# A change to a kernel

A Trainium2 kernel in raw Bass. Each change is traced through the code before it is run; then its result is given, and at the end why.

## The inputs

From the reference program:

~~~python
kernel_name = 'mk_adaln_d1_jaxref_r8_71baa8'
_drawn_inputs = setup_inputs
def setup_inputs(seed: int=0):
    np.random.seed(seed)
    _w = jnp.asarray
    def _L0_attn_setup():
        import jax, jax.numpy as jnp
        import numpy as np
        HIDDEN = 256
        KEY = 256
        EPS = 1e-05
        key = jax.random.key(seed)
        k1, k2, k3 = jax.random.split(key, 3)
        B, S = (4, 256)
        x = jax.random.normal(k1, (B, S, HIDDEN), dtype=jnp.float32)
        bq = 1.0 / np.sqrt(HIDDEN)
        qkv = jax.random.uniform(k2, (HIDDEN, KEY * 3), minval=-bq, maxval=bq, dtype=jnp.float32)
        bo = 1.0 / np.sqrt(KEY)
        o_proj = jax.random.uniform(k3, (KEY, HIDDEN), minval=-bo, maxval=bo, dtype=jnp.float32)
        gamma = jnp.ones((HIDDEN,), dtype=jnp.float32)
        beta = jnp.zeros((HIDDEN,), dtype=jnp.float32)
        return {'x': x, 'qkv': qkv, 'o_proj': o_proj, 'gamma': gamma, 'beta': beta}
    _L0_attn_in = _L0_attn_setup()
    def _L0_ffn_setup():
        import jax, jax.numpy as jnp
        import numpy as np
        TOP_K = 4
        key = jax.random.key(seed)
        ks = jax.random.split(key, 8)
        B, S, D, E, H, HS = (2, 256, 256, 16, 128, 512)
        scaled = lambda k, shape, fan: jax.random.normal(k, shape, jnp.float32) * fan ** (-0.5)
        return {'x': jax.random.normal(ks[0], (B, S, D), jnp.float32), 'w_router': scaled(ks[1], (D, E), D), 'we1': scaled(ks[2], (E, D, H), D), 'we3': scaled(ks[3], (E, D, H), D), 'we2': scaled(ks[4], (E, H, D), H), 'ws1': scaled(ks[5], (D, HS), D), 'ws3': scaled(ks[6], (D, HS), D), 'ws2': scaled(ks[7], (HS, D), HS)}
    _L0_ffn_in = _L0_ffn_setup()
    _L0_c = _w((lambda *s: np.random.randn(*s).astype(np.float32) * 0.05)(2, 256))
    _L0_wmod = _w((lambda *s: np.random.randn(*s).astype(np.float32) * 0.05)(256, 6 * 256) * 256 ** (-0.5))
    _d = {'L0_attn_x': _L0_attn_in['x'], 'L0_attn_qkv': _L0_attn_in['qkv'], 'L0_attn_o_proj': _L0_attn_in['o_proj'], 'L0_attn_gamma': _L0_attn_in['gamma'], 'L0_attn_beta': _L0_attn_in['beta'], 'L0_ffn_w_router': _L0_ffn_in['w_router'], 'L0_ffn_we1': _L0_ffn_in['we1'], 'L0_ffn_we3': _L0_ffn_in['we3'], 'L0_ffn_we2': _L0_ffn_in['we2'], 'L0_ffn_ws1': _L0_ffn_in['ws1'], 'L0_ffn_ws3': _L0_ffn_in['ws3'], 'L0_ffn_ws2': _L0_ffn_in['ws2'], 'L0_c': _L0_c, 'L0_wmod': _L0_wmod}
    _x0 = _d['L0_attn_x']
    _d['L0_attn_x'] = jax.random.normal(jax.random.fold_in(jax.random.key(seed), 1), (2, 1024, 256), dtype=_x0.dtype)
    del _x0
    return _d
def setup_inputs(seed=0):
    import zlib
    import numpy as np
    out = dict(_drawn_inputs(seed))
    spreads = {'L0_attn_gamma': (1.0, 0.6), 'L0_attn_beta': (0.0, 0.8)}
    factors = {'L0_attn_qkv': 5.127,
     'L0_attn_o_proj': 5.288,
     'L0_ffn_w_router': 3.585,
     'L0_ffn_we1': 3.366,
     'L0_ffn_we3': 3.273,
     'L0_ffn_we2': 3.227,
     'L0_ffn_ws1': 7.321,
     'L0_ffn_ws3': 6.899,
     'L0_ffn_ws2': 6.845}
    for name, (base, spread) in spreads.items():
        noise = np.random.default_rng([zlib.crc32(name.encode()), seed]).standard_normal(out[name].shape)
        drawn = base * np.exp(spread * noise) if base else spread * noise
        out[name] = jnp.asarray(drawn.astype(out[name].dtype))
    for name, factor in factors.items():
        out[name] = (out[name] * factor).astype(out[name].dtype)
    return out
~~~

## The kernel

This version passes the check below. Parts that the changes do not touch are left out, as marked.

~~~python
from contextlib import ExitStack
import concourse.bass as bass
from concourse import mybir
F32 = mybir.dt.float32
F32R = mybir.dt.float32r
I32 = mybir.dt.int32
U32 = mybir.dt.uint32
ALU = mybir.AluOpType
ACT = mybir.ActivationFunctionType
AX = mybir.AxisListType
PE_ENGINE, SP_ENGINE, DVE_ENGINE = mybir.EngineType.PE, mybir.EngineType.SP, mybir.EngineType.DVE
P = 128
D = 256
DC = D // P
B, S = 2, 1024
T = B * S
NT = S // P
TILES = B * NT
# ... lines 19 to 39 left out
KEY_SLOTS = NT + 2
# ... lines 41 to 64 left out
def slot_of(t):
    return t if t < KEY_SLOTS else t - KEY_SLOTS
def key_runs(first, end):
    runs = []
    for t in range(first, end):
        if runs and slot_of(t) == runs[-1][1] + runs[-1][2]:
            runs[-1][2] += 1
        else:
            runs.append([t - first, slot_of(t), 1])
    return runs
def units_of(t):
    row, i = divmod(t, NT)
    first = row * UNITS + (i if i < BT else BT + 2 * (i - BT))
    return [(first + n // BT, n, min(BT, i + 1 - n)) for n in range(0, i + 1, BT)]
UNITS = BT + 2 * (NT - BT)
PT_RING = 3
def tile_of_unit(u):
    row, v = divmod(u, UNITS)
    return row * NT + (v if v < BT else BT + (v - BT) // 2)
NG = TILES // BT
SENDS = {9: 4, 10: 4, 11: 4, 12: 4, 13: 4, 14: 4, 15: 4, 16: 4}
RANKED_AT = (7, 11, 15)
RESIDUAL_BY_VECTOR = 12
def norms_of(s):
    if s < 0:
        ahead = [[(n, t)] for n, t in ((1, s + 5), (2, s + 4)) if t >= 0]
        return ahead[::-1] if s == -3 else ahead
    later = ((1, s + 4), (2, s + 3)) if s > 0 else ()
    group = [(n, t) for n, t in (*later, (3, s - 2)) if 0 <= t < TILES]
    return [group] if group else []
POWERS = {}
for _group in (g for s in range(FIRST, LAST + 2) for g in norms_of(s)):
    _count = len(set(POWERS.values())) + 1
    for _norm in _group:
        POWERS[_norm] = _count
# ... lines 100 to 105 stand in the diff
    ctx = ExitStack()
    with ctx:
        def sem(name):
            return ctx.enter_context(nc.semaphore(name))
        ORIGIN = (nc.sbuf_base + 31) // 32 * 32
        A, Bq, C, X1, HR = 0, 15360, 32768, 40960, 45056
        MISC = 49664
        free = [MISC]
        def at(name, where, shape, dt=F32):
            return nc.alloc_sbuf_tensor_at(name, list(shape), dt, offset=ORIGIN + 4 * where)
        def sb(name, shape, dt=F32):
            n = 1
            for m in shape[1:]:
                n *= m
            where = free[0]
            free[0] += (n + 7) // 8 * 8
            return at(name, where, shape, dt)
        w_raw_s = at("w_raw_shared", A, [P, SH, WX])
        w_lo_s = at("w_lo_shared", A, [P, SH, WX], F32R)
        w_hi_s = at("w_hi_shared", A + 3072, [P, SH, WX], F32R)
        w_raw_r = at("w_raw_routed", A + 6144, [P, E, WX])
        w_lo_r = at("w_lo_routed", A + 6144, [P, E, WX], F32R)
        qkv_sb = at("qkv_sb", A, [P, DC, 3 * D])
        o_sb = at("o_sb", A + 1536, [P, DC, D])
        wmod_sb = at("wmod_sb", A + 2048, [P, DC, 6 * D])
        wT_sb = at("wT_sb", A + 5120, [P, 3, DC, D])
        x_in = at("x_in", A + 6656, [P, 4, D])
        h = at("h", A + 7680, [P, 2, D])
        xn = at("xn", A + 8192, [P, 2, D])
        xf = at("xf", A + 8704, [P, 2, DC, P])
# ... lines 136 to 166 left out
        x1 = at("x1", X1, [P, TILES, D])
# ... lines 168 to 187 left out
        earlier = sb("earlier", [P, P])
# ... lines 189 to 219 left out
        picked = sb("picked", [P, BT, E])
        cw = sb("cw", [P, BT, E])
        in_group = sb("in_group", [P, E, 1])
        reset_e = sb("reset_e", [P, BT, E])
        need = sb("need", [P, BT, 1])
        total = sb("total", [P, BT, 1])
        over = at("over", free[0], [P, E, E])
        matched = sb("matched", [P, TOPK, BT * E])
        tv = sb("tv", [P, 10])
        spare = sb("spare", [P, NTL])
        places = sb("places", [1, 2 * NTL + NTL], I32)
        assert ORIGIN + 4 * free[0] <= nc.sbuf_usable_end, (ORIGIN + 4 * free[0], nc.sbuf_usable_end)
        def r_part(at_, n):
            return rpool[:, at_:at_ + n]
        KS = KEY_SLOTS * P
        V_HI, Q_HI, V_LO, Q_LO = 0, KEY_SLOTS * D, KEY_SLOTS * D + 2 * D, 2 * KEY_SLOTS * D + 2 * D
        v_hi = r_part(V_HI, KEY_SLOTS * D).rearrange("p (t d) -> p t d", d=D)
        v_lo = r_part(V_LO, KEY_SLOTS * D).rearrange("p (t d) -> p t d", d=D)
        qT_hi = r_part(Q_HI, 2 * D).rearrange("p (s c t) -> p s c t", s=2, c=DC)
        qT_lo = r_part(Q_LO, 2 * D).rearrange("p (s c t) -> p s c t", s=2, c=DC)
        xnT_hi = r_part(6144, DC * KS).rearrange("p (c t) -> p c t", c=DC)
        xnT_lo = r_part(8704, DC * KS).rearrange("p (c t) -> p c t", c=DC)
        pT_hi = r_part(11264, 1536).rearrange("p (u k) -> p u k", k=BANK)
        pT_lo = r_part(12800, 1536).rearrange("p (u k) -> p u k", k=BANK)
        wqk_hi = r_part(14336, 512).rearrange("p (c d) -> p c d", c=DC)
        wqk_lo = r_part(14848, 512).rearrange("p (c d) -> p c d", c=DC)
        wvo_hi = r_part(15360, 1024).rearrange("p (b c d) -> p b c d", b=B, c=DC)
        wvo_lo = r_part(16384, 1024).rearrange("p (b c d) -> p b c d", b=B, c=DC)
        def vq(v0, q0, t):
# ... lines 249 to 254 stand in the diff
            return ps[:, 2 * (t % 2):2 * (t % 2) + 2, :].rearrange("p b n -> p (b n)")[:, 0:(t % NT + 1) * P]
        def pv_out(t):
            if t == TILES - 1:
                return ps[:, Y1, 0:D]
            return ps[:, 2 * (t % 2) + 1, 0:D]
        LG_AT, RANK_AT, COUNT_AT = D, D + 4 * E, D + 8 * E
        def pv_side(t, at_, n):
            bank = Y1 if t == TILES - 1 else 2 * (t % 2) + 1
            return ps[:, bank, at_:at_ + n]
        s_ld_c, s_ld_cols, s_ld_qkv, s_ld_o, s_ld_wr = (sem(n) for n in (
            "ld_c", "ld_cols", "ld_qkv", "ld_o", "ld_wr"))
        s_ld_wmod = [sem(f"ld_wmod{n}") for n in range(3)]
        s_ld_s, s_ld_w = sem("ld_w_shared"), [sem(f"ld_w{n}") for n in range(len(LOADS))]
        s_x = [sem(f"x_loaded{n}") for n in range(4)]
        s_out = sem("out_stored")
        s_const, s_ones, s_siluc, s_silub, s_gt, s_wt_mm, s_wt_a, s_wt_d = (sem(n) for n in (
            "const", "ones", "siluc", "silub", "gate_chain", "wT_mm", "wT_act", "wT_dve"))
        s_mod1_mm, s_ga_mm, s_cols_mm, s_gb_mm = (sem(n) for n in (
            "mod1_mm", "gate_a_mm", "mod_cols_mm", "gate_b_mm"))
        s_mod1, s_ga_raw, s_ga, s_cols, s_gb_raw = (sem(n) for n in (
            "mod1", "gate_a_raw", "gate_a", "mod_cols", "gate_b_raw"))
        s_gb = sem("gate_b")
        s_table, s_eps = sem("act_table"), sem("eps")
        s_constr, s_wqk_mm, s_wvo_mm, s_wvo_raw, s_wvf = (sem(n) for n in (
            "const_r", "wqk_mm", "wvo_mm", "wvo_raw", "wvo_gated"))
        s_wqk_hi, s_wqk_lo, s_wvo_hi, s_wvo_lo = (sem(n) for n in ("wqk_hi", "wqk_lo", "wvo_hi", "wvo_lo"))
        tl = {n: sem("t_" + n) for n in (
            "bn1", "stat1", "u", "h", "bn2", "stat2", "xlo", "negmax", "vqlo", "ptlo", "rinv", "x1", "bn3", "stat3",
            "hlo",
            "shift2", "shift3", "rmul", "resid", "z2", "h2row", "lg",
# ... lines 285 to 290 stand in the diff
            if t >= 0:
                eng.wait_ge(tl[stage_], t + 1)
        s_rt, s_shifted, s_rexp, s_lg_mm, s_rank_read = (sem(n) for n in (
            "router_chain", "shifted", "router_exp", "last_logits_mm", "rank_read"))
        s_chosen, s_carry, s_rank_mm, s_slots, s_tv, s_places_mm, s_places = (sem(n) for n in (
            "chosen", "carry", "rank_mm", "slots", "tile_values", "places_mm", "places"))
        s_empty, s_regions, s_ones2 = sem("empty_row"), sem("empty_regions"), sem("router_const")
        s_sent = sem("rows_sent")
        s_whi_s, s_wlo_s, s_whi_r, s_wlo_r = (sem(n) for n in (
            "w_hi_shared", "w_lo_shared", "w_hi_routed", "w_lo_routed"))
        s_ab, s_y, s_silu, s_g, s_gated, s_shared = (sem(n) for n in (
            "gate_up_mm", "down_mm", "silu", "g", "shared_gated", "shared_added"))
        s_xs = [sem(f"xs_loaded{n}") for n in range(RING)]
        s_own, s_kept = sem("own_places_loaded"), sem("ends_kept")
        s_back = [sem(f"y_sent{n}") for n in range(RING)]
        s_rxT, s_rxhi, s_rxlo, s_rgu, s_rsilu, s_rg, s_rgT, s_rghi, s_rglo, s_rdown, s_ry = (sem("r_" + n) for n in (
            "xT", "xhi", "xlo", "gate_up", "silu", "g", "gT", "ghi", "glo", "down", "y"))
        s_yin = [[sem(f"y_in{k}_{b}") for b in range(NB)] for k in (1, 2, 3)]
        s_mark_const, s_marks = sem("mark_const"), sem("marks")
        s_sum, s_scaled, s_done = sem("sums"), sem("rows_scaled"), sem("tiles_done")
        x_t = x.rearrange("b (i p) d -> b i p d", p=P)
        out_t = out.rearrange("b (i p) d -> (b i) p d", p=P)
        def load_routed(eng, first, end, sem_):
            for c in range(DC):
                rows = slice(c * P, (c + 1) * P)
                for w, to in ((we1, w1_at(c)), (we3, w3_at(c))):
                    eng.dma_start(w_raw_r[:, first:end, to:to + H],
                                  w[first:end, rows, :].rearrange("e p h -> p e h")).then_inc(sem_, 16)
            eng.dma_start(w_raw_r[:, first:end, W2:WX], we2[first:end].rearrange("e p d -> p e d")).then_inc(sem_, 16)
        def rows_of(n):
# ... lines 321 to 332 left out
        def _(sp):
            with nc.allow_non_contiguous_dma(reason="small column loads"):
                sp.dma_start(cols[:, 2:2 + B, :], c_in.rearrange("b (c p) -> p b c", p=P)).then_inc(s_ld_c, 16)
            def token_tile(t):
                done(sp, "resid", t - 4)
                sp.dma_start(x_in[:, t % 4, :], x_t[t // NT, t % NT]).then_inc(s_x[t % 4], 16)
# ... lines 339 to 415 left out
            for b in range(NB - 1):
                sp.wait_ge(s_done, b + 1)
                for t in range(b * BT, (b + 1) * BT):
                    sp.dma_start(out_t[t], x1[:, t, :]).then_inc(s_out, 16)
            for i in range(2):
                sp.wait_ge(s_done, NB + i)
                for t in range((2 * NB - 2 + i) * BT // 2, (2 * NB - 1 + i) * BT // 2):
                    sp.dma_start(out_t[t], x1[:, t, :]).then_inc(s_out, 16)
# ... lines 424 to 427 left out
        def _(pool):
# ... lines 429 to 472 left out
            def mean_shift(n, t):
                j = place_of(n, t)
                inverted(pool, n, t)
                nc.gpsimd.tensor_scalar(shift[:, n - 1, t % 4:t % 4 + 1], mv[:, n - 1, j, 0:1],
                                        rstd[:, n - 1, j:j + 1], -1.0, ALU.mult, ALU.mult
                                        ).then_inc(tl[f"shift{n}"], 1)
            def residual(t):
                done(pool, "h", t)
                if t % NT == 0:
                    pool.wait_ge(s_ga, t // NT + 1)
                nc.gpsimd.tensor_tensor(x1[:, t, :], h[:, t % 2, :], mod_a[:, t // NT, 2 * D:3 * D], ALU.mult
                                        ).then_inc(tl["rmul"], 1)
                done(pool, "rmul", t)
                nc.gpsimd.tensor_tensor(x1[:, t, :], x1[:, t, :], x_in[:, t % 4, :], ALU.add
                                        ).then_inc(tl["resid"], 1)
# ... lines 488 to 515 left out
            done(pool, "scores", TILES - 1)
# ... lines 517 to 530 left out
        def _(act):
# ... lines 532 to 550 left out
            nc.scalar.activation(ident_r[:], ident[:], ACT.Copy).then_inc(s_constr, 1)
            nc.scalar.activation(mask_r[:], mask_raw[:], ACT.Copy).then_inc(s_constr, 1)
            act.wait_ge(s_wt_mm, 1)
            nc.scalar.activation(wT_sb[:, 0, :, :], ps[:, 6, :].rearrange("p (k c) -> p k c", k=DC), ACT.Copy
                                 ).then_inc(s_wt_a, 1)
            act.wait_ge(s_wt_mm, 3)
            nc.scalar.activation(wT_sb[:, 2, :, :], ps[:, 5, :].rearrange("p (k c) -> p k c", k=DC), ACT.Copy
                                 ).then_inc(s_wt_a, 1)
            act.wait_ge(s_wqk_mm, 1)
            nc.scalar.activation(wqk_hi, ps[:, 6, :].rearrange("p (c d) -> p c d", c=DC), ACT.Copy,
                                 scale=D ** -0.5).then_inc(s_wqk_hi, 1)
            def wvo_copy():
                act.wait_ge(s_wvo_mm, 1)
                nc.scalar.activation(wT_sb[:, 2, :, :], ps[:, 7, :].rearrange("p (c d) -> p c d", c=DC), ACT.Copy
                                     ).then_inc(s_wvo_raw, 1)
            def wvo_split(b):
                act.wait_ge(s_wvf, b + 1)
                nc.scalar.activation(wvo_hi[:, b, :, :], wT_sb[:, b, :, :], ACT.Copy).then_inc(s_wvo_hi, 1)
            def gate_a_copy():
                act.wait_ge(s_ga_mm, 2)
                nc.scalar.activation(mod_a[:, 1, 2 * D:3 * D], ps[:, 3, 0:D], ACT.Copy).then_inc(s_ga_raw, 1)
            def gate_b_copy():
                act.wait_ge(s_gb_mm, 2)
                nc.scalar.activation(gate_b[:], ps[:, 5, :].rearrange("p (b d) -> p b d", b=B), ACT.Copy
                                     ).then_inc(s_gb_raw, 1)
            def split_shared(e):
                act.wait_ge(s_ld_s, 5 * 16)
                act.wait_ge(s_wvo_lo, B)
                nc.scalar.activation(w_hi_s[:, e, 0:W2], w_raw_s[:, e, 0:W2], ACT.Copy).then_inc(s_whi_s, 1)
            def split_routed(e):
                act.wait_ge(s_ld_w[LOAD_OF[e]], 5 * 16)
                done(act, "pv", TILES - 1)
                nc.scalar.activation(w_hi_r[:, e, :], w_raw_r[:, e, :], ACT.Copy).then_inc(s_whi_r, 1)
            def silu_step(n):
                bank, whole = unit(n)
                act.wait_ge(s_ab, n + 1)
                if n < 2:
                    done(act, "vq", TILES - 1)
# ... lines 589 to 592 left out
                nc.scalar.activation(whole, ps[:, bank, :], ACT.Silu).then_inc(s_silu, 1)
# ... lines 594 to 596 left out
            def norm2(t):
# ... lines 598 to 601 left out
                nc.scalar.activation(hrow[:, t, 0:D], x1[:, t, :], ACT.Identity, scale=rstd[:, 2, j:j + 1],
                                     bias=shift[:, 2, t % 4:t % 4 + 1]).then_inc(tl["z2"], 1)
            def norm2_cols(t):
# ... lines 605 to 608 left out
                for c in range(DC):
                    last = nc.scalar.activation(h2f[:, t % 2, c, :], ps[:, Y0, c * P:(c + 1) * P], ACT.Identity,
                                                scale=mod_cols[:, t // NT, 1, c:c + 1],
                                                bias=mod_cols[:, t // NT, 0, c:c + 1])
                last.then_inc(tl["h2f"], 1)
            def norm2_hi(t):
                b, j = divmod(t, BT)
                done(act, "h2f", t)
                nc.scalar.activation(h2T_hi[:, b, :, j * P:(j + 1) * P], h2f[:, t % 2, :, :], ACT.Copy
                                     ).then_inc(tl["hhi"], 1)
            def norm2_rows(t):
                done(act, "h2T", t + 1)
                nc.scalar.activation(hrow[:, t, 0:D], ps[:, Y0, D:2 * D], ACT.Copy).then_inc(tl["h2row"], 1)
            def norm1_rows(t):
                done(act, "shift2", t)
                done(act, "xT", t - 2)
                nc.scalar.activation(xn[:, t % 2, :], h[:, t % 2, :], ACT.Identity,
                                     scale=rstd[:, 1, place_of(2, t):place_of(2, t) + 1], bias=shift[:, 1, t % 4:t % 4 + 1]
                                     ).then_inc(tl["xn"], 1)
            for s in range(FIRST, LAST + 1):
# ... lines 629 to 638 left out
                if 0 <= t < TILES:
                    for u, first, n in units_of(t):
# ... lines 641 to 643 left out
                        nc.scalar.activation(pT_hi[:, u % PT_RING, 0:n * P], ps[:, X0 + u % 2, 0:n * P],
                                             ACT.Copy).then_inc(tl["pthi"], 1)
# ... lines 646 to 649 left out
                if 0 <= s - 5 and s < LAST:
                    norm2_rows(s - 5)
                if 0 <= s - 3 and s < LAST:
                    norm2(s - 3)
                if 0 <= s - 4:
                    norm2_hi(s - 4)
                t = s + 2
                if 0 <= t < TILES:
                    at = slot_of(t) * P
                    done(act, "xT", t)
                    if t == 0:
                        act.wait_ge(s_ld_cols, 32)
                    done(act, "xlo", t - 2)
                    for c in range(DC):
                        last = nc.scalar.activation(xf[:, t % 2, c, :], ps[:, Y0, c * P:(c + 1) * P], ACT.Identity,
                                                    scale=cols[:, 0, c:c + 1], bias=cols[:, 1, c:c + 1])
                    last.then_inc(tl["xf"], 1)
                    done(act, "xf", t)
                    if t >= KEY_SLOTS:
                        done(act, "scores", NT - 1)
                    nc.scalar.activation(xnT_hi[:, :, at:at + P], xf[:, t % 2, :, :], ACT.Copy
                                         ).then_inc(tl["xhi"], 1)
                t = s
                if 0 <= t < TILES:
                    done(act, "negmax", t)
                    if t >= 2:
                        done(act, "pT", units_of(t - 2)[-1][0])
                    done(act, "rinv", t - 4)
                    nc.scalar.activation(probs[:, t % 2, 0:(t % NT + 1) * P], score_banks(t), ACT.Exp,
                                         bias=negmax[:, t % 4:t % 4 + 1],
# ... lines 680 to 691 stand in the diff
                    norm1_rows(s + 3)
                if s == -2:
                    wvo_split(0)
                    load_table(ACT.Exp)
                if s == 5:
                    wvo_split(1)
                if s - 1 in RANKED_AT and s < LAST:
                    router_exp(RANKED_AT.index(s - 1))
                if 12 <= s < 12 + SH:
                    split_shared(s - 12)
            norm2(TILES - 2)
            norm2_cols(TILES - 3)
            norm2_rows(TILES - 4)
            silu_step(1)
            norm2(TILES - 1)
            norm2_cols(TILES - 2)
            norm2_rows(TILES - 3)
            norm2_hi(TILES - 3)
            norm2_hi(TILES - 2)
            splits = {3: [0, 1], 4: [2, 3], 5: [4, 5], 6: [6, 7], 7: [8, 9], 8: [10, 11], 9: [12], 10: [13, 14], 11: [15]}
            for n in range(2, UNITS_FIRST):
                silu_step(n)
                if n == 2:
                    norm2_cols(TILES - 1)
                    norm2_rows(TILES - 2)
                    norm2_hi(TILES - 1)
                if n == 3:
                    norm2_rows(TILES - 1)
                if n == 2:
                    router_exp(NG - 1)
# ... lines 722 to 724 left out
            def x_hi(n):
                act.wait_ge(s_rxT, n + 1)
                nc.scalar.activation(xT_hi[:, n % 2].rearrange("p i c t -> p (i c t)"), ps[:, 6 + n % 2, :], ACT.Copy
                                     ).then_inc(s_rxhi, 1)
            def g_rows_hi(n):
                act.wait_ge(s_rgT, n + 1)
                nc.scalar.activation(gT_hi[:, n % 2].rearrange("p i t -> p (i t)"), ps[:, 2 + n % 2, 0:2 * P],
                                     ACT.Copy).then_inc(s_rghi, 1)
# ... lines 733 to 736 left out
            def y_rows(n):
# ... lines 738 to 741 left out
                nc.scalar.activation(y_sb[:, r].rearrange("p i d -> p (i d)"), ps[:, 4 + n % 2, :], ACT.Copy
# ... lines 743 to 759 left out
        def _(dve):
# ... lines 761 to 796 left out
            def gate_a(b):
# ... lines 798 to 801 left out
                else:
                    dve.wait_ge(s_ga_raw, 1)
                    dve.wait_ge(s_ga, 1)
                    gate(dst, dst, gate_tmp[:, b, :]).then_inc(s_ga, 1)
            def wqk_split():
                dve.wait_ge(s_wqk_hi, 1)
                nc.vector.scalar_tensor_tensor(out=wqk_lo, in0=ps[:, 6, :].rearrange("p (c d) -> p c d", c=DC),
                                               scalar=D ** -0.5, in1=wqk_hi.bitcast(F32), op0=ALU.mult,
                                               op1=ALU.subtract).then_inc(s_wqk_lo, 1)
            def wvo_gate(b):
                dve.wait_ge(s_wvo_raw, 1)
                dve.wait_ge(s_ga, b + 1)
                for c in range(DC):
                    last = nc.vector.tensor_tensor(wT_sb[:, b, c, :], wT_sb[:, 2, c, :], mod_a[:, b, 2 * D:3 * D],
                                                   ALU.mult)
                last.then_inc(s_wvf, 1)
            def wvo_split(b):
                dve.wait_ge(s_wvo_hi, b + 1)
                nc.vector.tensor_tensor(wvo_lo[:, b, :, :], wT_sb[:, b, :, :], wvo_hi[:, b, :, :].bitcast(F32),
                                        ALU.subtract).then_inc(s_wvo_lo, 1)
            def modulation2():
                dve.wait_ge(s_cols_mm, 1)
                for half in range(2):
                    for c in range(DC):
                        src = ps[:, 4, (half * DC + c) * B:(half * DC + c + 1) * B]
                        last = nc.vector.tensor_scalar(mod_cols[:, :, half, c], src, float(half), None, ALU.add)
                last.then_inc(s_cols, 1)
            def gate_b_chain():
                dve.wait_ge(s_gb_raw, 1)
                dve.wait_ge(s_ga, 2)
                gate(gate_b[:], gate_b[:], gate_tmp[:]).then_inc(s_gb, 1)
            def stats(n, src, t):
                done(dve, f"stat{n}", t - 4)
                nc.vector.bn_stats(bn[:, n - 1, place_of(n, t), :], src).then_inc(tl[f"bn{n}"], 1)
            def stats_end(n, t, read_by):
                done(dve, f"bn{n}", t)
                done(dve, read_by, t - 4)
                if n == 1 and t >= 4:
                    inverted(dve, n, t - 4)
                nc.vector.bn_aggr(mv[:, n - 1, place_of(n, t), :], bn[:, n - 1, place_of(n, t), :]).then_inc(tl[f"stat{n}"], 1)
            def x_lo(t):
                at = slot_of(t) * P
                done(dve, "xhi", t)
# ... lines 845 to 850 stand in the diff
            def norm2_lo(t):
                b, j = divmod(t, BT)
                done(dve, "hhi", t)
                tok = slice(j * P, (j + 1) * P)
                nc.vector.tensor_tensor(h2T_lo[:, b, :, tok], h2f[:, t % 2, :, :],
                                        h2T_hi[:, b, :, tok].bitcast(F32), ALU.subtract).then_inc(tl["hlo"], 1)
            chain = [0]
            def link(ins):
                chain[0] += 1
                ins.then_inc(s_rt, 1)
            def settle():
                dve.wait_ge(s_rt, chain[0])
            full = (P, BT, E)
            def flat(m):
                return m[:].rearrange("p a b -> p (a b)")
            def logits(t):
                if t < TILES - 3:
                    done(dve, "pv", t + 3)
                    src = pv_side(t + 3, LG_AT, E)
                else:
                    dve.wait_ge(s_lg_mm, t - (TILES - 3) + 1)
                    src = ps[:, Y1, LG_AT + (t - (TILES - 4)) * E:LG_AT + (t - (TILES - 4) + 1) * E]
                nc.vector.tensor_copy(lg[:, t // BT % 2, t % BT, :], src).then_inc(tl["lg"], 1)
            def route_choose(g):
                mine = lg[:, g % 2]
                done(dve, "lg", BT * g + BT - 1)
                if g == 0:
                    dve.wait_ge(s_ones2, 11)
                for t in range(BT):
                    link(nc.vector.max(top8[:, t, :], mine[:, t, :]))
                settle()
                nc.vector.tensor_tensor(cw[:], mine, top8[:, :, 0:1].broadcast_to(full), ALU.subtract
# ... lines 883 to 906 left out
            def rank_read(g):
# ... lines 908 to 910 left out
                src = ps[:, Y1, RANK_AT:RANK_AT + BT * E] if g == NG - 1 else pv_side(RANKED_AT[g], RANK_AT, BT * E)
# ... lines 912 to 914 left out
            def route_slots(g):
                tiles = slice(g * BT, (g + 1) * BT)
                def end_of(m, i):
                    return m[:, tiles, D:ROW].rearrange("p t (e two) -> p t e two", two=2)[:, :, :, i]
# ... lines 919 to 940 left out
            def route_places():
# ... lines 942 to 944 left out
                link(nc.vector.tensor_copy(count, ps[:, Y1, COUNT_AT:COUNT_AT + E]))
# ... lines 946 to 956 left out
                link(nc.vector.tensor_tensor(from_, upto, tiles_of, ALU.subtract))
                link(nc.vector.tensor_scalar(past, upto, lane[:], None, ALU.is_le))
                settle()
                link(nc.vector.scalar_tensor_tensor(out=own, in0=from_, scalar=lane[:], in1=past, op0=ALU.is_le,
                                                    op1=ALU.subtract))
# ... lines 962 to 969 left out
                link(nc.vector.tensor_scalar(tv[:, 3:4], lane[:], tv[:, 1:2], float(P), ALU.subtract, ALU.mult))
                link(nc.vector.tensor_scalar(tv[:, 4:5], tv[:, 2:3], float(P), None, ALU.subtract))
# ... lines 972 to 980 left out
                nc.vector.tensor_tensor(tv[:, 8:9], tv[:, 3:4], tv[:, 4:5], ALU.subtract).then_inc(s_tv, 1)
# ... lines 982 to 1007 left out
            def split_shared(e):
                dve.wait_ge(s_whi_s, e + 1)
                nc.vector.tensor_tensor(w_lo_s[:, e, 0:W2], w_raw_s[:, e, 0:W2], w_hi_s[:, e, 0:W2].bitcast(F32),
                                        ALU.subtract).then_inc(s_wlo_s, 1)
            def split_routed(e):
                dve.wait_ge(s_whi_r, e + 1)
                nc.vector.tensor_tensor(w_lo_r[:, e, :], w_raw_r[:, e, :], w_hi_r[:, e, :].bitcast(F32),
                                        ALU.subtract).then_inc(s_wlo_r, 1)
            def g_step(n):
                bank, whole = unit(n)
                dve.wait_ge(s_silu, n + 1)
                nc.vector.scalar_tensor_tensor(out=whole, in0=whole, scalar=1.0 / (TOPK + 1), in1=ps[:, bank + 1, :],
                                               op0=ALU.mult, op1=ALU.mult).then_inc(s_g, 1)
            def shared_out(b):
# ... lines 1022 to 1032 left out
                mine = x1[:, b * BT:(b + 1) * BT, :]
# ... lines 1034 to 1053 left out
            def finish(b):
                mine = x1[:, b * BT:(b + 1) * BT, :]
# ... lines 1056 to 1063 left out
            def last_rows(i):
                j = 2 * NB - 2 + i
                mine = x1[:, j * BT // 2:(j + 1) * BT // 2, :]
# ... lines 1067 to 1069 left out
            def residual_scaled(t):
                done(dve, "resid", t - 1)
                nc.vector.tensor_tensor(x1[:, t, :], h[:, t % 2, :], mod_a[:, t // NT, 2 * D:3 * D], ALU.mult
                                        ).then_inc(tl["rmul"], 1)
            def residual_added(t):
                done(dve, "rmul", t)
                nc.vector.tensor_tensor(x1[:, t, :], x1[:, t, :], x_in[:, t % 4, :], ALU.add
                                        ).then_inc(tl["resid"], 1)
# ... lines 1078 to 1080 left out
            def norm1_centred(c):
# ... lines 1082 to 1084 left out
                if c % NT == 0:
                    dve.wait_ge(s_mod1, 2 * (c // NT + 1))
                nc.vector.scalar_tensor_tensor(out=h[:, c % 2, :], in0=x_in[:, c % 4, :],
                                               scalar=mv[:, 0, c % 4, 0:1], in1=mod_a[:, c // NT, D:2 * D],
                                               op0=ALU.subtract, op1=ALU.mult).then_inc(tl["u"], 1)
            def norm1_scaled(c):
                inverted(dve, 1, c)
                done(dve, "u", c)
                nc.vector.scalar_tensor_tensor(out=h[:, c % 2, :], in0=h[:, c % 2, :],
                                               scalar=rstd[:, 0, c % 4:c % 4 + 1], in1=mod_a[:, c // NT, 0:D],
                                               op0=ALU.mult, op1=ALU.add).then_inc(tl["h"], 1)
# ... lines 1096 to 1134 left out
            for s in range(0, LAST + 1):
                t = s - 1
                if 0 <= t < TILES:
                    for u, first, n in units_of(t):
                        done(dve, "pthi", u)
                        nc.vector.tensor_tensor(pT_lo[:, u % PT_RING, 0:n * P], ps[:, X0 + u % 2, 0:n * P],
                                                pT_hi[:, u % PT_RING, 0:n * P].bitcast(F32), ALU.subtract
                                                ).then_inc(tl["ptlo"], 1)
                t = s
                if 0 <= t < TILES:
                    done(dve, "scores", t)
                    done(dve, "exp", t - 4)
                    nc.vector.tensor_reduce(negmax[:, t % 4:t % 4 + 1], score_banks(t), AX.X, ALU.max,
                                            negate=True).then_inc(tl["negmax"], 1)
# ... lines 1149 to 1162 left out
                if 0 <= t < TILES:
                    done(dve, "exp", t)
                    done(dve, "x1", t - 4)
                    nc.vector.reciprocal(rinv[:, t % 4:t % 4 + 1], rowsum[:, t % 4:t % 4 + 1]
                                         ).then_inc(tl["rinv"], 1)
# ... lines 1168 to 1172 left out
                if 0 <= t < TILES:
# ... lines 1174 to 1180 left out
                    nc.vector.scalar_tensor_tensor(out=x1[:, t, :], in0=pv_out(t),
                                                   scalar=rinv[:, t % 4:t % 4 + 1], in1=x1[:, t, :],
                                                   op0=ALU.mult, op1=ALU.add).then_inc(tl["x1"], 1)
# ... lines 1184 to 1187 left out
                if 0 <= t < TILES:
                    done(dve, "x1", t)
                    stats(3, x1[:, t, :], t)
# ... lines 1191 to 1253 left out
            def x_lo_rows(n):
                keep_ends(n)
                dve.wait_ge(s_rxhi, n + 1)
                nc.vector.tensor_tensor(xT_lo[:, n % 2].rearrange("p i c t -> p (i c t)"), ps[:, 6 + n % 2, :],
                                        xT_hi[:, n % 2].rearrange("p i c t -> p (i c t)").bitcast(F32), ALU.subtract
                                        ).then_inc(s_rxlo, 1)
            def g_rows_lo(n):
                dve.wait_ge(s_rghi, n + 1)
                nc.vector.tensor_tensor(gT_lo[:, n % 2].rearrange("p i t -> p (i t)"), ps[:, 2 + n % 2, 0:2 * P],
                                        gT_hi[:, n % 2].rearrange("p i t -> p (i t)").bitcast(F32), ALU.subtract
# ... lines 1264 to 1310 left out
        def _(pe):
            def split3(dst, w, x_, first, last):
                nc.tensor.matmul(dst, w[0], x_[0], start=first, stop=False)
                nc.tensor.matmul(dst, w[0], x_[1], start=False, stop=False)
                return nc.tensor.matmul(dst, w[1], x_[0], start=False, stop=last)
# ... lines 1316 to 1330 left out
            for m, bank in ((0, 6), (1, 7), (2, 5)):
                for k in range(DC):
                    for c in range(DC):
                        last = nc.tensor.transpose(ps[:, bank, k * D + c * P:k * D + (c + 1) * P],
# ... lines 1335 to 1369 left out
            def transpose_back(t):
# ... lines 1371 to 1383 left out
                last.then_inc(tl["h2T"], 1)
# ... lines 1385 to 1404 left out
            def tile_places():
                pe.wait_ge(s_carry, NG)
                nc.tensor.matmul(ps[:, Y1, COUNT_AT:COUNT_AT + E], ones[:], carry[:, NG % 2, :], start=True, stop=True)
# ... lines 1408 to 1413 left out
            def gate_up(n):
# ... lines 1415 to 1421 left out
                for bank, to in ((first, w1_at), (first + 1, w3_at)):
                    if n == 0 and to is w3_at:
                        done(pe, "x1", TILES - 2)
                    for c in range(DC):
                        cols_ = slice(to(c), to(c) + H)
                        last = split3(ps[:, bank, :], (w_hi_s[:, e, cols_], w_lo_s[:, e, cols_]),
                                      (h2T_hi[:, b, c, :], h2T_lo[:, b, c, :]), c == 0, c == DC - 1)
                last.then_inc(s_ab, 1)
            def down(n, tiles=range(BT)):
                b, e = divmod(n, SH)
                pe.wait_ge(s_g, n + 1)
                for j in tiles:
# ... lines 1434 to 1436 left out
                    tok = slice(j * P, (j + 1) * P)
                    last = nc.tensor.matmul(to, unit(n)[1][:, tok], w_raw_s[:, e, W2:WX],
                                            start=(e == 0 and b < NB - 1 and j % 2 == 0), stop=(e == SH - 1),
                                            skip_group_check=True)
                if BT - 1 in tiles or n == UNITS_SH - 1:
                    last.then_inc(s_y, 1)
            def place_sum(k, first):
                pe.wait_ge(s_yin[max(k, 1) - 1][NB - 1], 32 if k < 2 else 16)
                for j in range(BT):
                    nc.tensor.matmul(ps[:, 4 + j // 2, j % 2 * D:(j % 2 + 1) * D], ident[:],
                                     y_in[k][:, (NB - 1) * BT + j, :], start=(first and j % 2 == 0), stop=False,
                                     skip_group_check=True)
            for s in range(FIRST, LAST + 1):
                if s == -1:
                    modulation1()
                    gate_a()
                if s == 0:
                    gate_b(0)
                    gate_b(1)
                t = s - 1
                if 0 <= t < TILES:
                    if t == 0:
                        pe.wait_ge(s_cols, 1)
                    if t == 1:
                        pe.wait_ge(s_gb_raw, 1)
                    done(pe, "exp", t)
                    for u, first, n in units_of(t):
                        done(pe, "ptlo", u - 2)
                        for j in range(n):
                            last = nc.tensor.transpose(ps[:, X0 + u % 2, j * P:(j + 1) * P],
                                                       probs[:, t % 2, (first + j) * P:(first + j + 1) * P], ident[:])
# ... lines 1468 to 1474 stand in the diff
                        pe.wait_ge(s_mod1, 2)
                    if t == 1:
                        pe.wait_ge(s_ga, 1)
                    row0, i = t // NT * NT, t % NT
                    for first in range(0, i + 1, BT):
                        end = min(first + BT, i + 1)
                        dst = ps[:, 2 * (t % 2) + first // BT, :]
                        own = end == i + 1
                        if first > 0:
                            done(pe, "x1", t - 2)
                        for off, slot, n in key_runs(row0 + first, row0 + end):
                            masked = own and first + off + n == end
                            keys = slice(slot * P, (slot + n) * P)
                            for c in range(DC):
                                last = split3(dst[:, off * P:(off + n) * P],
                                              (qT_hi[:, t % 2, c, :], qT_lo[:, t % 2, c, :]),
                                              (xnT_hi[:, c, keys], xnT_lo[:, c, keys]), c == 0,
                                              c == DC - 1 and not masked)
                        if own:
                            last = nc.tensor.matmul(dst[:, (i - first) * P:(i - first + 1) * P], ident_r[:],
                                                    mask_r[:], start=False, stop=True)
                    last.then_inc(tl["scores"], 1)
                t = s + 2
                if 0 <= t < TILES:
                    done(pe, "xn", t)
                    done(pe, "xf", t - 1)
                    done(pe, "h2f", t - 6)
                    done(pe, "h2row", t - 7)
                    if t == 0:
                        pe.wait_ge(s_wqk_lo, 1)
                    for c in range(DC):
                        last = nc.tensor.transpose(ps[:, Y0, c * P:(c + 1) * P], xn[:, t % 2, c * P:(c + 1) * P],
                                                   ident[:])
                    last.then_inc(tl["xT"], 1)
                if s == -1:
                    modulation2()
                t = s + 1
                if 0 <= t < TILES:
                    done(pe, "xlo", t)
                    done(pe, "vqlo", t - 1)
# ... lines 1515 to 1529 stand in the diff
                t = s - 1
                if 0 <= t < TILES:
                    done(pe, "x1", t - 2)
                    if t == 0:
                        pe.wait_ge(s_mod1, 4)
                    if t == 1:
                        pe.wait_ge(s_ga_raw, 1)
                    if t in RANKED_AT:
                        rank(RANKED_AT.index(t), pv_side(t, RANK_AT, BT * E))
                    if t >= 3:
                        logits(t - 3, pv_side(t, LG_AT, E))
                    row0, i = t // NT * NT, t % NT
                    for u, first, n in units_of(t):
                        done(pe, "ptlo", u)
                        for j in range(n):
                            slot = slot_of(row0 + first + j)
                            last = split3(pv_out(t),
                                          [m[:, u % PT_RING, j * P:(j + 1) * P] for m in (pT_hi, pT_lo)],
                                          [m[:, slot, :] for m in (v_hi, v_lo)],
                                          first + j == 0, first + j == i)
                    last.then_inc(tl["pv"], 1)
                if 0 <= s - 3 and s < LAST:
                    transpose_back(s - 3)
                if s == LAST - 1:
                    done(pe, "exp", TILES - 2)
                    gate_up(0)
            def last_logits(t):
                done(pe, "x1", TILES - 1)
                done(pe, "lg", t - 1)
                logits(t, ps[:, Y1, LG_AT + (t - (TILES - 4)) * E:LG_AT + (t - (TILES - 4) + 1) * E]
# ... lines 1560 to 1563 left out
            for n in range(2, UNITS_FIRST):
# ... lines 1565 to 1572 left out
                if n == 4:
                    done(pe, "lg", TILES - 1)
                    tile_places()
                    rank(NG - 1, ps[:, Y1, RANK_AT:RANK_AT + BT * E])
# ... lines 1577 to 1600 left out
            def rows_gate_up(n, of):
# ... lines 1602 to 1607 left out
                for i in tiles_of(n):
                    for c in range(DC):
                        last = split3(ps[:, n % 2, i * D:(i + 1) * D],
# ... lines 1611 to 1621 left out
            def rows_down(n, of):
# ... lines 1623 to 1627 left out
                for i in tiles_of(n):
                    last = split3(ps[:, 4 + n % 2, i * D:(i + 1) * D], (gT_hi[:, n % 2, i, :], gT_lo[:, n % 2, i, :]),
# ... lines 1630 to 1685 left out
~~~

## The check

Each version is built for the chip and then run in the instruction-level simulator with its race detector on. The run must end, and the outputs must be finite and agree with the reference within bounds. A version can fail by a data race, a semaphore race, a deadlock, NaN or inf, wrong values, a read of memory that it has not written, or a refusal by the build. The simulator fills memory that was never written with NaN and refuses most reads of bytes that still belong to an earlier tile. The race detector takes semaphore waits and drains, with what follows from them, as order. Queue order serves between TensorE's matmuls and transposes, except in the row-tile case below; on another engine it does not order a compute instruction's write after an earlier compute instruction's read, whatever the distance. It also counts as data races, when nothing orders them, two engines on one PSUM bank and 32-partition quadrant, reads included; two matmuls from different row tiles of one tiling mode into one bank and quadrant; and two Pool instructions in which different Q7 cores both read or both write the same 16 partitions, the cores being counted from each operand's start partition. A wait on an engine's compute instruction covers its earlier compute instructions. Most reads of SBUF or PSUM bytes last written under another tensor's name are refused, padding included.

## Change 1, to the kernel above

~~~diff
--- before.py
+++ after.py
@@ -100,6 +100,7 @@
 def place_of(n, t):
     return (t + n - 1) % 4
 UNITS_FIRST = 12
+QUERY_FIRST = {1: 3, 2: 3, 3: 1}
 def adaln_block(nc, x, qkv, o_proj, gamma, beta, w_router, we1, we3, we2, ws1, ws3, ws2, c_in, wmod, out):
     xg = nc.dram_tensor("xg_rows", (XG_ROWS, ROW), F32, kind="Internal").ap()
     yb = nc.dram_tensor("y_rows", (Y_ROWS, D), F32, kind="Internal").ap()
@@ -249,6 +250,10 @@
             at = v0 + slot_of(t) * D
             apart = q0 + t % 2 * D - at
             return r_part(at, 2 * apart).rearrange("p (two x) -> p two x", two=2)[:, :, 0:D]
+        def v_of(v0, t):
+            return r_part(v0 + slot_of(t) * D, D)
+        def q_of(q0, t):
+            return r_part(q0 + t % 2 * D, D)
         ps = ctx.enter_context(nc.psum_tensor("ps", [P, 8, BANK], F32))
         X0, Y0, Y1, TR = 4, 6, 7, 6
         def score_banks(t):
@@ -285,6 +290,7 @@
             "xT", "vq", "scores", "pT", "h2T", "pv",
             "xn", "xf", "xhi", "exp", "vqhi", "pthi", "h2f", "hhi")}
         s_veps, s_rstd = sem("variance_eps"), sem("inverse_std")
+        s_q, s_qhi, s_qlo = (sem(n) for n in ("query_mm", "query_hi", "query_lo"))
         def inverted(eng, n, t):
             eng.wait_ge(s_rstd, POWERS[n, t])
         def done(eng, stage_, t):
@@ -680,12 +686,19 @@
                                          accum_out=rowsum[:, t % 4:t % 4 + 1]).then_inc(tl["exp"], 1)
                 t = s + 1
                 if 0 <= t < TILES:
+                    if t in QUERY_FIRST:
+                        act.wait_ge(s_q, t)
+                        done(act, "scores", t - 2)
+                        nc.scalar.activation(q_of(Q_HI, t), ps[:, Y1, D:2 * D], ACT.Copy).then_inc(s_qhi, 1)
                     done(act, "vq", t)
                     done(act, "scores", t - 2)
                     if t >= KEY_SLOTS:
                         done(act, "pv", NT - 1)
-                    nc.scalar.activation(vq(V_HI, Q_HI, t), ps[:, Y1, :].rearrange("p (two x) -> p two x", two=2),
-                                         ACT.Copy).then_inc(tl["vqhi"], 1)
+                    if t in QUERY_FIRST:
+                        nc.scalar.activation(v_of(V_HI, t), ps[:, QUERY_FIRST[t], 0:D], ACT.Copy).then_inc(tl["vqhi"], 1)
+                    else:
+                        nc.scalar.activation(vq(V_HI, Q_HI, t), ps[:, Y1, :].rearrange("p (two x) -> p two x", two=2),
+                                             ACT.Copy).then_inc(tl["vqhi"], 1)
                 if s == -1:
                     gate_a_copy()
                 if 0 <= s + 3 < TILES:
@@ -845,6 +858,14 @@
                 nc.vector.tensor_tensor(xnT_lo[:, :, at:at + P], xf[:, t % 2, :, :],
                                         xnT_hi[:, :, at:at + P].bitcast(F32), ALU.subtract).then_inc(tl["xlo"], 1)
             def vq_lo(t):
+                if t in QUERY_FIRST:
+                    dve.wait_ge(s_qhi, t)
+                    nc.vector.tensor_tensor(q_of(Q_LO, t), ps[:, Y1, D:2 * D], q_of(Q_HI, t).bitcast(F32),
+                                            ALU.subtract).then_inc(s_qlo, 1)
+                    done(dve, "vqhi", t)
+                    nc.vector.tensor_tensor(v_of(V_LO, t), ps[:, QUERY_FIRST[t], 0:D], v_of(V_HI, t).bitcast(F32),
+                                            ALU.subtract).then_inc(tl["vqlo"], 1)
+                    return
                 done(dve, "vqhi", t)
                 nc.vector.tensor_tensor(vq(V_LO, Q_LO, t), ps[:, Y1, :].rearrange("p (two x) -> p two x", two=2),
                                         vq(V_HI, Q_HI, t).bitcast(F32), ALU.subtract).then_inc(tl["vqlo"], 1)
@@ -1468,7 +1489,10 @@
                         last.then_inc(tl["pT"], 1)
                 t = s
                 if 0 <= t < TILES:
-                    done(pe, "vqlo", t)
+                    if t in QUERY_FIRST:
+                        pe.wait_ge(s_qlo, t)
+                    else:
+                        done(pe, "vqlo", t)
                     done(pe, "exp", t - 2)
                     if t == 0:
                         pe.wait_ge(s_constr, 2)
@@ -1515,15 +1539,27 @@
                     if t % NT == 0:
                         pe.wait_ge(s_wvo_lo, t // NT + 1)
                     tok = slice(slot_of(t) * P, (slot_of(t) + 1) * P)
-                    for c in range(DC):
-                        split3(ps[:, Y1, 0:D], (xnT_hi[:, c, tok], xnT_lo[:, c, tok]),
-                               (wvo_hi[:, t // NT, c, :], wvo_lo[:, t // NT, c, :]), c == 0, c == DC - 1)
-                    for m in range(DC):
+                    def values(bank):
                         for c in range(DC):
-                            last = split3(ps[:, Y1, D + m * P:D + (m + 1) * P],
-                                          (wqk_hi[:, c, m * P:(m + 1) * P], wqk_lo[:, c, m * P:(m + 1) * P]),
-                                          (xnT_hi[:, c, tok], xnT_lo[:, c, tok]), c == 0, c == DC - 1)
-                    last.then_inc(tl["vq"], 1)
+                            last = split3(ps[:, bank, 0:D], (xnT_hi[:, c, tok], xnT_lo[:, c, tok]),
+                                          (wvo_hi[:, t // NT, c, :], wvo_lo[:, t // NT, c, :]), c == 0, c == DC - 1)
+                        return last
+                    def queries():
+                        for m in range(DC):
+                            for c in range(DC):
+                                last = split3(ps[:, Y1, D + m * P:D + (m + 1) * P],
+                                              (wqk_hi[:, c, m * P:(m + 1) * P], wqk_lo[:, c, m * P:(m + 1) * P]),
+                                              (xnT_hi[:, c, tok], xnT_lo[:, c, tok]), c == 0, c == DC - 1)
+                        return last
+                    if t in QUERY_FIRST:
+                        queries().then_inc(s_q, 1)
+                        if t == 1:
+                            pe.wait_ge(s_ga_raw, 1)
+                        done(pe, "x1", t - 3)
+                        values(QUERY_FIRST[t]).then_inc(tl["vq"], 1)
+                    else:
+                        values(Y1)
+                        queries().then_inc(tl["vq"], 1)
                 if s == LAST:
                     gate_up(1)
                     transpose_back(s - 3)
~~~

### Trace

1. The diff, hunk by hunk.
- `QUERY_FIRST = {1: 3, 2: 3, 3: 1}` maps tiles 1, 2, 3 to PSUM banks 3, 3, 1.
- `v_of` and `q_of` are single 256-column pieces of `rpool`.
- New semaphores: `s_q`, `s_qhi`, `s_qlo`.
- ScalarE: for t in 1..3 the copy of `ps[:, Y1, :]` becomes a query copy from Y1 columns D:2D and a value copy from bank 3 or 1, columns 0:D.
- VectorE `vq_lo`: the same split.
- TensorE scores: `s_qlo >= t` replaces the `vqlo` wait for t = 1..3.
- TensorE vq: queries go first into Y1, then values into bank 3/3/1, behind `s_ga_raw` (t == 1) and `x1` t-3.

2. Are the new views the same bytes as the old ones? `vq(V_HI, Q_HI, t)` starts at `v0 + slot_of(t) * D`, and its second piece is at `q0 + t % 2 * D`. For t=3, `v_of` gives V_HI+768 and `q_of` gives Q_HI+256, the same addresses. In the old copy PSUM columns 0:D went to V and D:2D to Q, and the new copies keep that. `qT_hi` is "(s c t)", so offset m*128 inside a slot matches PSUM column D+m*P. The shapes are [P, 256] on both sides. PSUM is only read by ScalarE and VectorE here, and each VectorE op has one PSUM input and one SBUF input. These operands are legal, since a VectorE instruction may take one tensor from PSUM.

3. Semaphore counts. `s_q`, `s_qhi` and `s_qlo` each rise by 1 for t = 1, 2, 3, reaching 1, 2, 3, and the waits ask for `t`. Each has one incrementing engine. `vq`, `vqhi` and `vqlo` still rise once per tile, so `done(..., t)` still means t+1. No count is shifted.

4. TensorE at s=0, t=1. Order: gate_b twice, scores(0), xT(2), then vq(1) after `xlo` 1 and `vqlo` 0. Queries write Y1, and values write bank 3. Who else holds bank 3? `gate_a_copy` reads `ps[:, 3, 0:D]` on ScalarE at s=-1 and increments `s_ga_raw`; the new `pe.wait_ge(s_ga_raw, 1)` precedes `values(3)`. The gate_a body for b=0 is left out. Scores(1), which writes bank 2, carries `pe.wait_ge(s_ga, 1)`, and the old first use of bank 3, pv(1), carried only `s_ga_raw`. The printed lines thus place gate 0 in bank 2 and gate 1 in bank 3.
Could that wait hang? ScalarE reaches `gate_a_copy` after vqhi(0), which needs vq(0) from TensorE at s=-1. All of it is earlier, so there is no cycle.

5. s=1. pT(0) uses bank 4, and scores(1) writes bank 2 after `s_qlo` 1. VectorE may still be reading bank 3 for v_lo(1), a different bank. Does scores(1) read anything not ready? Its q slot 1 hi and lo are covered, as `s_qlo` 1 follows `s_qhi` 1. xnT slots 0 and 1 were covered by `xlo` 1 before vq(1). Then vq(2) waits `xlo` 2 and `vqlo` 1. The latter covers the VectorE reads of Y1 and bank 3, and through `s_qhi` and `vqhi` the ScalarE reads too. Queries(2) and values(2) into bank 3 are therefore ordered. `done(pe, "x1", -1)` is empty, and no pv has used bank 3 yet. Next pv(0) writes bank 1; its v slot 0 is long ready.

6. s=2. Scores(2) writes bank 0 after `s_qlo` 2 and `exp` 0. vq(3) waits `xlo` 3, `vqlo` 2, then after its queries `x1` 0. Bank 1 last held pv(0), which is read by x1(0) in VectorE, so that wait protects it. Then pv(1) writes bank 3: were values(2) read? The `vqlo` 2 wait in the same iteration, before it, closes that. pv(1) also reads v slot 1, covered likewise.

7. s=3 and s=4. Scores(3) writes bank 2 behind `s_qlo` 3 while v_lo(3) may read bank 1. vq(4), on the ordinary path, waits `vqlo` 3, freeing Y1 and bank 1. Then pv(2) writes bank 1 and reads v slots 0..2. pv(3) at s=4 reads slot 3 and writes bank 3. Scores(4) writes bank 1 for `first` = 4 behind `x1` 2. Every pv(t) thus follows `vqlo` t+1.

8. Does the earlier `x1` 0 wait deadlock? x1(0) needs pv(0), rinv(0) and resid(0). The VectorE line fixing its t is left out. However, scores(4) at s=4 already waits `x1` 2, and negmax(4) precedes the x1 block of its VectorE iteration and needs scores(4). So x1(2) must stand in iteration 3 or earlier, that is t = s-1, and x1(0) sits in iteration 1. vq_lo(3) needs vqhi(3), which ScalarE issues after exp(2), after negmax(2) in iteration 2. It is hence after x1(0). On ScalarE, only work after vqhi(3) at s=2, such as xn(5), is held by the new wait. If x1(t) depended on xn(t+5), scores(4) waiting on `x1` 2 would already close a cycle through vq(5) and xn(7). The early wait has no loop.

9. Overwrites of the q slots. ScalarE writes `q_of(Q_HI, t)` after `scores` t-2; for t=3 that is scores(1), the last reader of slot 1. VectorE's `q_of(Q_LO, t)` waits `s_qhi` t, which follows that. Does ScalarE at t=4 overwrite Q_HI slot 0 while VectorE reads it for q_lo(2)? It waits scores(2), which itself waited `s_qlo` 2. For t=5, scores(3) waited `s_qlo` 3. The v slots 1..3 have no earlier reader, and slots 11..13 take the ordinary path with `pv` 7.

10. Bank conflicts between engines within one tile. TensorE writes values in bank 3/1 while ScalarE reads Y1. ScalarE reads bank 3/1 (after `vq` t) while VectorE reads Y1 (after `s_qhi`). VectorE reads bank 3/1 only after `vqhi` t. xT writes Y0. Exp and negmax for t ≤ 3 span (t+1)*128 ≤ 512 columns, one bank, 0 or 2. No pair meets.

11. Accumulation bits. Each group starts at c == 0 and finishes before the next begins; the start clears only bits, as the Trainium skill's PSUM page says. Values in bank 3 or 1 run outside any open pv group, since pv groups open and close within their own block. The logits columns in those banks begin with pv(3) at s=4, after the last values write there at s=2. Finished data is not affected.

12. Weighing. The riskiest new access is `values(1)` on `ps[:, 3, 0:D]` for t=3, over pv(0)'s result; `done(pe, "x1", t - 3)` closes it. Next comes pv(1) over values(2) in bank 3, closed by `done(pe, "vqlo", t - 1)` in vq(3). The arithmetic is unchanged. Residual doubt lies in left-out setup users of bank 3 and the total of semaphores with three added. The forecast is that the version passes.

Verdict before the run: it passes the check (chance of passing: 92 in 100).

### Result

The version passed the check. It also gave the right result on a Trainium2 chip.

## Why change 1 passed

A near version failed with a data race:

~~~text
PsumBankConflict: PSUM bank conflict (core 0): Activation READ(ps) and the earlier PE WRITE(ps) both use PSUM bank 7, partitions 0-31, and nothing orders them: the earlier instruction is PE instruction #67 and engine Activation is only synchronized with PE instructions through #61.
Prior Instruction I-5180 :  PE Matmult out=[dt.float32@ps_set+3584:[[4096, 128], [1, 256]]] in=[dt.float32r@rpool_67_set+15616:[[17408, 128], [1, 256]], dt.float32r@rpool_67_set+9984:[[17408, 128], [1, 128]]] start_tensor_calc=False stop_tensor_calc=True tile_size=(128, 128) tile_position=(0, 0)  update:S[t_vq]++1
[cut]
~~~

From that version to this one (the hunks that bear on the fault; 2 others are left out):

~~~diff
--- before.py
+++ after.py
@@ -101,5 +101,5 @@
     return (t + n - 1) % 4
 UNITS_FIRST = 12
-QUERY_FIRST = 4
+QUERY_FIRST = {1: 3, 2: 3, 3: 1}
 def adaln_block(nc, x, qkv, o_proj, gamma, beta, w_router, we1, we3, we2, ws1, ws3, ws2, c_in, wmod, out):
     xg = nc.dram_tensor("xg_rows", (XG_ROWS, ROW), F32, kind="Internal").ap()
@@ -695,6 +695,6 @@
                     if t >= KEY_SLOTS:
                         done(act, "pv", NT - 1)
-                    if t < QUERY_FIRST:
-                        nc.scalar.activation(v_of(V_HI, t), ps[:, Y1, 0:D], ACT.Copy).then_inc(tl["vqhi"], 1)
+                    if t in QUERY_FIRST:
+                        nc.scalar.activation(v_of(V_HI, t), ps[:, QUERY_FIRST[t], 0:D], ACT.Copy).then_inc(tl["vqhi"], 1)
                     else:
                         nc.scalar.activation(vq(V_HI, Q_HI, t), ps[:, Y1, :].rearrange("p (two x) -> p two x", two=2),
@@ -859,10 +859,10 @@
                                         xnT_hi[:, :, at:at + P].bitcast(F32), ALU.subtract).then_inc(tl["xlo"], 1)
             def vq_lo(t):
-                if t < QUERY_FIRST:
-                    dve.wait_ge(s_qhi, t + 1)
+                if t in QUERY_FIRST:
+                    dve.wait_ge(s_qhi, t)
                     nc.vector.tensor_tensor(q_of(Q_LO, t), ps[:, Y1, D:2 * D], q_of(Q_HI, t).bitcast(F32),
                                             ALU.subtract).then_inc(s_qlo, 1)
                     done(dve, "vqhi", t)
-                    nc.vector.tensor_tensor(v_of(V_LO, t), ps[:, Y1, 0:D], v_of(V_HI, t).bitcast(F32),
+                    nc.vector.tensor_tensor(v_of(V_LO, t), ps[:, QUERY_FIRST[t], 0:D], v_of(V_HI, t).bitcast(F32),
                                             ALU.subtract).then_inc(tl["vqlo"], 1)
                     return
@@ -1540,7 +1540,7 @@
                         pe.wait_ge(s_wvo_lo, t // NT + 1)
                     tok = slice(slot_of(t) * P, (slot_of(t) + 1) * P)
-                    def values():
+                    def values(bank):
                         for c in range(DC):
-                            last = split3(ps[:, Y1, 0:D], (xnT_hi[:, c, tok], xnT_lo[:, c, tok]),
+                            last = split3(ps[:, bank, 0:D], (xnT_hi[:, c, tok], xnT_lo[:, c, tok]),
                                           (wvo_hi[:, t // NT, c, :], wvo_lo[:, t // NT, c, :]), c == 0, c == DC - 1)
                         return last
@@ -1552,9 +1552,12 @@
                                               (xnT_hi[:, c, tok], xnT_lo[:, c, tok]), c == 0, c == DC - 1)
                         return last
-                    if t < QUERY_FIRST:
+                    if t in QUERY_FIRST:
                         queries().then_inc(s_q, 1)
-                        values().then_inc(tl["vq"], 1)
+                        if t == 1:
+                            pe.wait_ge(s_ga_raw, 1)
+                        done(pe, "x1", t - 3)
+                        values(QUERY_FIRST[t]).then_inc(tl["vq"], 1)
                     else:
-                        values()
+                        values(Y1)
                         queries().then_inc(tl["vq"], 1)
                 if s == LAST:
~~~

In both versions ScalarE may copy the query half of bank 7 (`Y1`) once `s_q` rises, while TensorE is still issuing the value matmuls. The check above states the rule: two engines on one PSUM bank and 32-partition quadrant, with nothing ordering them, are a race, so disjoint columns do not help. The Trainium skill's PSUM page says such a pair raises an error on the chip.

The near version wrote the values to `ps[:, Y1, 0:D]`. Its message names a PE write at 3584 = 7·512, updating `t_vq`. The operands are 15616 = 15360+256 (`wvo_hi`, c=1) and 9984 = 8704+1280 (`xnT_lo`, c=1, slot 0). This is therefore tile 0's last value matmul. ScalarE was covered through #61, six short of #67, and `values` issues 2·3 = 6 matmuls. The reader is likely the `q_of` copy.

Here tile 0 is not in `QUERY_FIRST`, so its joint copy waits for `vq`. Tiles 1 to 3 go through `values(QUERY_FIRST[t])` into banks 3, 3, 1.

The borrowed banks hold by `pe.wait_ge(s_ga_raw, 1)`, `done(pe, "x1", t - 3)` over pv(0) in bank 1, and `done(pe, "vqlo", t - 1)` before bank 3 is reused.

The trace in hindsight. The forecast was right. Step 10 decided it: "TensorE writes values in bank 3/1 while ScalarE reads Y1". Steps 4 to 7 close the borrowed banks.

Step 4 is false in "carried only `s_ga_raw`": pv(1) also waits `done(pe, "ptlo", u)`. Step 9 is false in "slots 11..13": `KEY_SLOTS` is 8+2 = 10, so these are tiles 11 to 13, in slots 1 to 3. Step 12 is false in "`values(1)` on `ps[:, 3, 0:D]` for t=3": the access is `ps[:, 1, 0:D]`, where pv(0) lies.

Step 4 rested on the left-out gate_a body, and step 12 left other bank users and the semaphore total open. The passing run settles these for the simulator, and the correct chip result for that run.

To carry over. When one PSUM bank's result is split so that another engine may read the first half early, check which bank the remaining matmuls write. If they move to another bank, check that its last reader and its next writer are both ordered with them.
